# A change to a kernel

A Trainium2 kernel in raw Bass. Each change is traced through the code before it is run; then its result is given, and at the end why.

## The inputs

From the reference program:

~~~python
kernel_name = 'mk_metaformer_d4_conv_nchw256_r2_1d916c'
~~~

The reference program's inputs, by name, type and shape:

~~~text
x: float32 [8, 128, 32, 32]
L0_conv_w_off: float32 [27, 128, 3, 3]
L0_conv_b_off: float32 [27]
L0_conv_w_conv: float32 [128, 1152]
L0_ffn_gate_w: float32 [128, 8]
L0_ffn_gate_b: float32 [8]
L0_ffn_W1: float32 [8, 128, 256]
L0_ffn_b1: float32 [8, 256]
L0_ffn_W2: float32 [8, 256, 128]
L0_ffn_b2: float32 [8, 128]
L1_conv_weight: float32 [128, 128, 3, 3]
L1_conv_bias: float32 [128]
L1_ffn_W_gat: float32 [128, 16]
L1_ffn_att_src: float32 [4, 4]
L1_ffn_att_dst: float32 [4, 4]
L1_ffn_b_gat: float32 [16]
L1_ffn_ln_gamma: float32 [16]
L1_ffn_ln_beta: float32 [16]
L1_ffn_W1: float32 [4, 128, 256]
L1_ffn_b1: float32 [4, 256]
L1_ffn_W2: float32 [4, 256, 128]
L1_ffn_b2: float32 [4, 128]
L1_ffn_edge_index: int32 [2, 524288]
L2_conv_W_in: float32 [128, 512]
L2_conv_conv_w: float32 [256, 1, 4]
L2_conv_conv_b: float32 [256]
L2_conv_W_x: float32 [256, 40]
L2_conv_W_dt: float32 [8, 256]
L2_conv_b_dt: float32 [256]
L2_conv_A_log: float32 [256, 16]
L2_conv_D: float32 [256]
L2_conv_W_out: float32 [256, 128]
L2_ffn_router_w: float32 [8, 128]
L2_ffn_w1: float32 [8, 128, 128]
L2_ffn_b1: float32 [8, 128]
L2_ffn_w2: float32 [8, 128, 128]
L2_ffn_b2: float32 [8, 128]
L3_conv_W: float32 [128, 128, 3, 3]
L3_ffn_gate_w: float32 [128, 8]
L3_ffn_gate_b: float32 [8]
L3_ffn_w1: float32 [8, 128, 512]
L3_ffn_b1: float32 [8, 512]
L3_ffn_w2: float32 [8, 512, 128]
L3_ffn_b2: float32 [8, 128]
~~~

## The kernel

This version passes the check below. Parts that the changes do not touch are left out, as marked.

~~~python
from contextlib import ExitStack
import numpy as np
import concourse.bass as bass
from concourse import mybir
FP32 = mybir.dt.float32
I32 = mybir.dt.int32
U32 = mybir.dt.uint32
BF16 = mybir.dt.bfloat16
ALU = mybir.AluOpType
ACT = mybir.ActivationFunctionType
AX = mybir.AxisListType
P = 128
IMAGES, SIDE = 8, 32
POS = SIDE * SIDE
TOKENS = IMAGES * POS
BLK = 512
BLOCKS = TOKENS // BLK
TILES = TOKENS // P
PADDED = SIDE + 2
TAPS = 9
HUGE = 1.0e30
class Link:
    def __init__(self, eng, sem, base=0, apart=False):
        self.eng, self.sem, self.base, self.n, self.apart = eng, sem, base, 0, apart
    def __call__(self, ins):
        self.n += 1
        ins.then_inc(self.sem, 1)
        self.eng.wait_ge(self.sem, self.base + self.n)
        if self.apart:
            self.eng.nop(nofuse=True)
class Core:
    def __init__(self, nc, a, ctx):
        self.nc, self.a, self.ctx, self.sems = nc, a, ctx, []
        self.x = ctx.enter_context(nc.sbuf_tensor("x_act", [P, TOKENS], FP32))
        self.pad = ctx.enter_context(nc.sbuf_tensor("normed", [P, IMAGES * PADDED * PADDED], FP32))
        self.ident = ctx.enter_context(nc.sbuf_tensor("identity", [P, P], FP32))
        self.ones = ctx.enter_context(nc.sbuf_tensor("ones_row", [1, P], FP32))
        self.mean = ctx.enter_context(nc.sbuf_tensor("mean_matrix", [P, P], FP32))
        self.scores = ctx.enter_context(nc.sbuf_tensor("scores", [P, TILES, 4], FP32))
        self.pair = [ctx.enter_context(nc.psum_tensor(f"banks{i}", [P, 2 * BLK], FP32)) for i in range(4)]
        self.bank = [self.pair[i // 2][:, (i % 2) * BLK:(i % 2 + 1) * BLK] for i in range(8)]
    def sem(self, name):
        self.sems.append(self.nc.alloc_semaphore(name=name))
        return self.sems[-1]
# ... lines 45 to 48 left out
    def image(self, b):
        return self.pad[:, :].rearrange("p (b y x) -> p b y x", b=IMAGES, y=PADDED)[:, b, :, :]
# ... lines 51 to 55 left out
        def _(sp):
            for b in range(IMAGES):
                sp.dma_start(K.x[:, b * POS:(b + 1) * POS], a["x"][b].rearrange("c y x -> c (y x)")).then_inc(x_in, 16)
            sp.dma_start(K.ident[:, :], a["identity"]).then_inc(const, 16)
            sp.wait_ge(x_in, 16 * IMAGES)
            sp.wait_ge(const, 16)
        @block.vector
        def _(dve):
            dve.memset(K.mean[:, :], 1.0 / P)
            dve.memset(K.ones[:, :], 1.0)
# ... lines 66 to 70 left out
        def _(sp):
            for b in range(IMAGES):
                sp.dma_start(a["out"][b].rearrange("c y x -> c (y x)"), K.x[:, b * POS:(b + 1) * POS]).then_inc(stored, 16)
            sp.wait_ge(stored, 16 * IMAGES)
def layernorm(K, tag, eps, padded):
    nc = K.nc
    sem = lambda name: K.sem(f"{tag}_{name}")
# ... lines 78 to 87 left out
    def grid(t):
        return t.rearrange("p (y x) -> p y x", x=SIDE) if padded else t
    with ExitStack() as ctx:
        sq = [ctx.enter_context(nc.sbuf_tensor(f"{tag}_sq{h}", [P, BLK], FP32)) for h in range(TURN)]
        row = ctx.enter_context(nc.sbuf_tensor(f"{tag}_row", [1, TOKENS], FP32))
        deal = ctx.enter_context(nc.sbuf_tensor(f"{tag}_deal", [P, TILES + 1], FP32))
        mean, var, scale = K.bank[0:4], K.bank[4:8], K.bank[0:4]
        with nc.Block() as block:
            @block.sync
            def _(sp):
                sp.wait_ge(row_ready, BLOCKS)
                sp.dma_start(deal[:, 0:TILES], row[:, :].rearrange("o (p t) -> o p t", p=P)).then_inc(dealt, 16)
                sp.wait_ge(inverted, 1)
                sp.dma_start(row[:, :].rearrange("o (p t) -> o p t", p=P), deal[:, 0:TILES]).then_inc(gathered, 16)
# ... lines 102 to 129 left out
            def _(dve):
# ... lines 131 to 135 left out
                with dve.Fori(0, BLOCKS // TURN) as i:
                    for h in range(TURN):
                        dve.wait_ge(mean_ready, i * TURN + h + 1)
                        dve.tensor_tensor(view(i, h), grid(K.x[:, columns(i, h)]), grid(mean[h][:, :]), ALU.subtract).then_inc(centred, 1)
                dve.wait_ge(rooted, 1)
                dve.reciprocal(deal[:, 0:TILES], deal[:, 0:TILES]).then_inc(inverted, 1)
                with dve.Fori(0, BLOCKS // TURN) as i:
                    for h in range(TURN):
                        dve.wait_ge(spread, i * TURN + h + 1)
                        dve.tensor_tensor(view(i, h), view(i, h), grid(scale[h][:, :]), ALU.mult).then_inc(normed, 1)
# ... lines 146 to 149 left out
        last = pe.matmul(out, weights[:, t, :], rhs, start=(t == 0), stop=(t == TAPS - 1))
    return last
def conv_residual(K, tag, weight, bias=None):
    nc = K.nc
    loaded, w_ready, conv_done, added = K.sem(tag + "_w_loaded"), K.sem(tag + "_w_ready"), K.sem(tag + "_conv_done"), K.sem(tag + "_added")
    chain = K.sem(tag + "_chain")
    extreme, reduced = K.sem(tag + "_extreme"), K.sem(tag + "_reduced")
    with ExitStack() as ctx:
        w = ctx.enter_context(nc.sbuf_tensor(tag + "_w", [P, TAPS, P], FP32))
        bt = ctx.enter_context(nc.sbuf_tensor(tag + "_bias", [P, 1], FP32))
        s = ctx.enter_context(nc.sbuf_tensor(tag + "_scales", [P, 8], FP32))
        acc = K.bank[0:2]
        with nc.Block() as block:
            @block.sync
            def _(sp):
                sp.dma_start(w[:, :, :], weight).then_inc(loaded, 16)
                if bias is not None:
                    sp.dma_start(bt[:, :], bias).then_inc(loaded, 16)
            @block.gpsimd
            def _(pool):
                if bias is not None:
                    pool.wait_ge(extreme, 1)
                    pool.partition_all_reduce(s[:, 2:4], s[:, 0:2], P, bass.bass_isa.ReduceOp.max).then_inc(reduced, 1)
            @block.tensor
            def _(pe):
                pe.wait_ge(w_ready, 1)
                with pe.Fori(0, IMAGES) as i:
                    for h in range(2):
                        pe.wait_ge(added, i * 2 + h + 1)
                        conv_taps(pe, K, i, h, acc[h][:, :], w).then_inc(conv_done, 1)
            @block.vector
            def _(dve):
                dve.wait_ge(loaded, 16 if bias is None else 32)
                if bias is None:
                    dve.memset(bt[:, :], 0.0).then_inc(w_ready, 1)
                    dve.wait_ge(w_ready, 1)
                else:
                    link = Link(dve, chain)
                    flat = w[:, :, :].rearrange("p t o -> p (t o)")
                    link(dve.tensor_reduce(s[:, 0:1], flat, AX.X, ALU.max))
                    link(dve.tensor_reduce(s[:, 1:2], flat, AX.X, ALU.min))
                    dve.tensor_scalar(s[:, 1:2], s[:, 1:2], -1.0, None, ALU.mult).then_inc(extreme, 1)
                    dve.wait_ge(reduced, 1)
                    magic = 12582912.0
                    link(dve.tensor_tensor(s[:, 4:5], s[:, 2:3], s[:, 3:4], ALU.add))
                    link(dve.tensor_scalar(s[:, 4:5], s[:, 4:5], 1.0 / 255.0, None, ALU.mult))
                    link(dve.reciprocal(s[:, 6:7], s[:, 4:5]))
                    link(dve.tensor_tensor(s[:, 5:6], s[:, 2:3], s[:, 6:7], ALU.mult))
                    link(dve.tensor_scalar(s[:, 5:6], s[:, 5:6], -1.0, 255.0, ALU.mult, ALU.add))
                    link(dve.tensor_scalar(s[:, 5:6], s[:, 5:6], 0.0, 255.0, ALU.max, ALU.min))
                    link(dve.tensor_scalar(s[:, 5:6], s[:, 5:6], magic, -magic, ALU.add, ALU.add))
                    link(dve.tensor_scalar(flat, flat, s[:, 6:7], s[:, 5:6], ALU.mult, ALU.add))
                    link(dve.tensor_scalar(flat, flat, 0.0, 255.0, ALU.max, ALU.min))
                    link(dve.tensor_scalar(flat, flat, magic, -magic, ALU.add, ALU.add))
                    dve.tensor_scalar(flat, flat, s[:, 5:6], s[:, 4:5], ALU.subtract, ALU.mult).then_inc(w_ready, 1)
                dve.sem_inc(added, 2)
                with dve.Fori(0, IMAGES) as i:
                    for h in range(2):
# ... lines 208 to 363 stand in the diff
    link(dve.tensor_tensor(tmp, v, wide(top), ALU.is_equal))
    link(dve.tensor_tensor(tmp, tmp, idx, ALU.mult))
    link(dve.tensor_reduce(m, tmp, AX.X, ALU.min))
    link(dve.tensor_tensor(hot, idx, wide(m), ALU.is_equal))
def moe(K, tag, E, F, kind, names):
    nc, a = K.nc, K.a
    C = F // P
    STEPS = E * C
    w1d, b1d, w2d, b2d, gwd, gbd = [a[n] if n else None for n in names]
    s = lambda n: K.sem(f"{tag}_{n}")
    loaded = s("loaded")
    R = 3 * E
    with ExitStack() as ctx:
        sb = lambda n, shape, dt=FP32: ctx.enter_context(nc.sbuf_tensor(f"{tag}_{n}", shape, dt))
        gT, g16 = sb("gT", [R, TOKENS]), sb("g16", [R, TOKENS], BF16)
        L = sb("L", [P, TILES, E])
        w1 = sb("w1", [P, E, F])
        b1, b2 = sb("b1", [P, STEPS]), sb("b2", [R, P])
        pick32, pick = sb("pick32", [R, E]), sb("pick", [R, E], BF16)
        wload, w2_in, pick_in, pick_ready = s("weights_in"), s("w2_in"), s("pick_in"), s("pick_ready")
        with ExitStack() as inner:
            sc = lambda n, shape: inner.enter_context(nc.sbuf_tensor(f"{tag}_{n}", shape, FP32))
            gw, gb = sc("gw", [P, E]), sc("gb", [P, E])
            idx, tmp, hot1, hot2, p, p2 = [sc(n, [P, TILES, E]) for n in ("idx", "tmp", "hot1", "hot2", "p", "p2")]
            m, m1, m2, den = [sc(n, [P, TILES]) for n in ("m", "m1", "m2", "den")]
            parts = sc("parts", [P, TILES, 3, E])
            coarse, middle = [inner.enter_context(nc.sbuf_tensor(f"{tag}_{n}", [P, TILES, E], BF16)) for n in ("coarse", "middle")]
            hot3 = sc("hot3", [P, TILES, 3, E]) if kind == "first" else None
            hotT = sc("hotT", [R, TOKENS]) if kind == "first" else None
            zero = sc("zero", [R, 1]) if kind == "first" else None
            logits, shifted, exped, chain = s("logits"), s("shifted"), s("exped"), s("chain")
            gated, turned, copied, idx_in = s("gated"), s("turned"), s("copied"), s("idx_in")
            wide = lambda t: t[:, :].unsqueeze(2).broadcast_to([P, TILES, E])
            turns = [(parts, gT)] + ([(hot3, hotT)] if kind == "first" else [])
            with nc.Block() as block:
                @block.sync
                def _(sp):
                    if kind != "given":
                        sp.dma_start(gw[:, :], gwd).then_inc(loaded, 16)
                    sp.dma_start(idx[:, :, :], a[f"index{E}"]).then_inc(idx_in, 16)
# ... lines 404 to 409 left out
                    sp.dma_start(pick32[:, :], a[f"pick{E}"]).then_inc(pick_in, 16)
                @block.tensor
                def _(pe):
                    if kind != "given":
                        pe.wait_ge(loaded, 16)
                        for t in range(TILES):
                            last = pe.matmul(K.bank[0][:, t * E:(t + 1) * E], K.pad[:, t * P:(t + 1) * P], gw[:, :], start=True, stop=True)
# ... lines 417 to 419 left out
                    for src, _ in turns:
                        for g in range(BLOCKS):
# ... lines 422 to 425 left out
                            last.then_inc(turned, 1)
                            n += 1
                @block.scalar
                def _(act):
                    act.wait_ge(shifted, 1)
                    act.activation(p[:, :, :], tmp[:, :, :], ACT.Exp).then_inc(exped, 1)
                    n = 0
                    for _, dst in turns:
                        for g in range(BLOCKS):
                            act.wait_ge(turned, n + 1)
                            act.copy(dst[:, g * BLK:(g + 1) * BLK], K.bank[1 + n % 2][0:R, :]).then_inc(copied, 1)
                            n += 1
# ... lines 438 to 510 left out
        gate_spread, hid_ready, act_done, hid_gated, y_ready, added, ychain = (
            s("gate_spread"), s("hidden_ready"), s("activated"), s("hidden_gated"), s("y_ready"), s("added"), s("ychain"))
        LAG = 2
        with nc.Block() as block:
            @block.sync
            def _(sp):
                sp.dma_start(w2[:, :, :], w2d.rearrange("e (c f) d -> f (e c) d", f=P)).then_inc(w2_in, 16)
            @block.tensor
            def _(pe):
# ... lines 520 to 522 left out
                with pe.Fori(0, IMAGES) as i:
                    for h in range(2):
                        n = i * 2 + h
                        cols = bass.ds(i * POS + h * BLK, BLK)
# ... lines 527 to 541 left out
            def _(act):
                if kind != "first":
                    act.preload_act_table_set("gelu_and_others")
                act.wait_ge(wload, 16 * 5)
                with act.Fori(0, IMAGES) as i:
                    for h in range(2):
                        n = i * 2 + h
                        for k in range(STEPS):
                            act.wait_ge(hid_ready, n * STEPS + k + 1)
                            act.activation(hid[k % 3][:, :], h_bank[k % 3][:, :], ACT.Relu if kind == "first" else ACT.Gelu, bias=b1[:, k:k + 1]).then_inc(act_done, 1)
            @block.vector
            def _(dve):
# ... lines 554 to 556 left out
                with dve.Fori(0, IMAGES) as i:
                    for h in range(2):
# ... lines 559 to 565 left out
                        blk = K.x[:, bass.ds(i * POS + h * BLK, BLK)]
# ... lines 567 to 584 left out
D_INNER, D_STATE, D_CONV, DT_RANK = 256, 16, 4, 8
# ... lines 586 to 588 left out
DT_ROWS = 96
ROWS = DT_ROWS + DT_RANK
# ... lines 591 to 597 left out
def state_space(K, tag):
    nc, a = K.nc, K.a
    sem = lambda name: K.sem(f"{tag}_{name}")
# ... lines 601 to 605 left out
    loaded, const_ready, diag_ready, chain = sem("loaded"), sem("const_ready"), sem("diag_ready"), sem("chain_act")
    xm_made, conv_made, rows_made, dt_made, gate_made, out_made = [
        sem(n) for n in ("xm_made", "conv_made", "rows_made", "dt_made", "gate_made", "out_made")]
    xm_ready, raw_ready, xs_ready, rows_ready, logged, dt_ready = [
        sem(n) for n in ("xm_ready", "raw_ready", "xs_ready", "rows_ready", "logged", "dt_ready")]
    coarse_ready, remnant_ready, finer_ready, split_done = [sem(n) for n in ("coarse_ready", "remnant_ready", "finer_ready", "split_done")]
    gate_ready, sg_ready, y_gated, out_added = [sem(n) for n in ("gate_ready", "sg_ready", "y_gated", "out_added")]
    rows_stored, dtx_ready, fed, decay_ready, scanned, carried = [
        sem(n) for n in ("rows_stored", "dtx_ready", "fed", "decay_ready", "scanned", "carried")]
    c_spread, weighted_dve, weighted_pool, summed_dve, summed_pool, y_out = [
        sem(n) for n in ("c_spread", "weighted_dve", "weighted_pool", "summed_dve", "summed_pool", "y_out")]
# ... lines 617 to 626 left out
    with ExitStack() as ctx:
        sb = lambda n, shape, dt=FP32: ctx.enter_context(nc.sbuf_tensor(f"{tag}_{n}", shape, dt))
# ... lines 629 to 635 left out
        rest, remnant = sb("rest", [ROWS, POS]), sb("remnant", [DT_ROWS, POS])
        pick = sb("pick", [DT_ROWS, 2 * D_STATE], BF16)
        parts = [sb(f"parts{j}", [DT_ROWS, POS], BF16) for j in range(2)]
# ... lines 639 to 645 left out
        y_bank, c_bank, bank = K.bank[4:6], K.bank[6], K.bank[7]
        both = lambda t: t[:, :].unsqueeze(1).broadcast_to([P, HALVES, BLK])
        piece = lambda c: slice(c * BLK, (c + 1) * BLK)
        grid = lambda t: t.rearrange("p (y x) -> p y x", x=SIDE)
# ... lines 650 to 1048 left out
LANE = 128
CHUNK = P * LANE
EC = EDGES // CHUNK
# ... lines 1052 to 1054 left out
ROW = HEADS * (1 + EXPERTS1)
STATE = HEADS * (2 + EXPERTS1)
NODE_BITS, EDGE_BITS, LANE_BITS = 13, 19, 7
# ... lines 1058 to 1073 left out
    low = 1 << bit
# ... lines 1075 to 1083 left out
        last = dve.tensor_tensor(b[:, :, d, :, 1, :], x, z, ALU.min if d else ALU.max)
# ... lines 1085 to 1087 left out
    sem = lambda name: K.sem(f"{tag}_{name}")
    loaded, steps, turned, moved = sem("edges_loaded"), sem("steps"), sem("turned"), sem("moved")
# ... lines 1090 to 1098 left out
            def _(sp):
                for j in range(2):
                    sp.dma_start(raw[j][:, :], a["L1_ffn_edge_index"][j].rearrange("(p f) -> p f", p=P)).then_inc(loaded, 16)
                sp.dma_start(sign[:, :], a["sort_sign"]).then_inc(loaded, 16)
                sp.wait_ge(zeros_made, 1)
                for table in tables:
                    n, width = EDGES // P // ZERO_ROWS, ZERO_ROWS * table.shape[1]
                    sp.dma_start(table.rearrange("(p n e) f -> p n (e f)", p=P, n=n), zeros[:, 0:width].unsqueeze(1).broadcast_to([P, n, width])).then_inc(cleared, 16)
                sp.wait_ge(cleared, 16 * len(tables))
            @block.gpsimd
            def _(pool):
                pool.memset(zeros, 0.0).then_inc(zeros_made, 1)
# ... lines 1111 to 1141 left out
            def _(act):
                cur, turns = 0, 0
                for what, layout, bit, direction, k in plan:
                    if what == "turn":
                        for q in (2, 3):
                            act.wait_ge(turned, 4 * turns + q + 1)
                            move(act, True, layout, k, q, keys[1 - cur]).then_inc(moved, 1)
                        turns += 1
                    cur = 1 - cur
# ... lines 1151 to 1183 left out
def graph_attention(K, tag):
    nc, a = K.nc, K.a
    sem = lambda name: K.sem(f"{tag}_{name}")
    dram = lambda n, shape: nc.dram_tensor(f"{tag}_{n}", shape, FP32, kind="Internal").ap()
# ... lines 1188 to 1190 left out
    with ExitStack() as ctx:
        sb = lambda n, shape, dt=FP32: ctx.enter_context(nc.sbuf_tensor(f"{tag}_{n}", shape, dt))
        count, first, end = sb("count", [P, TILES]), sb("first", [P, TILES]), sb("end", [P, TILES])
# ... lines 1194 to 1196 left out
        with ExitStack() as outer:
# ... lines 1198 to 1201 left out
            with ExitStack() as inner:
                keys = [inner.enter_context(nc.sbuf_tensor(f"{tag}_keys{j}", [P, COLS], FP32)) for j in range(2)]
# ... lines 1204 to 1211 left out
        sb = lambda n, shape, dt=FP32: ctx.enter_context(K.nc.sbuf_tensor(f"{tag}_{n}", shape, dt))
        self.src_idx, self.dstf, self.node_rows, self.dst_rows = src_idx, dstf, node_rows, dst_rows
        self.idx = [sb(f"idx{j}", [P, LANE + 1], I32) for j in range(2)]
        self.rows = [sb(f"rows{j}", [P, LANE, HEADS, 1 + EXPERTS1]) for j in range(2)]
        self.begin = [sb(f"begin{j}", [P, HEADS]) for j in range(2)]
        self.idx_ready = K.sem(f"{tag}_idx_ready")
        self.rows_in, self.first_in = [[K.sem(f"{tag}_{n}{j}") for j in range(2)] for n in ("rows_in", "first_in")]
# ... lines 1219 to 1222 left out
        pool.indirect_dma_start(out=self.begin[j][:, :], out_offset=None, in_=self.dst_rows,
                                in_offset=bass.IndirectOffsetOnAxis(ap=self.idx[j][:, LANE:LANE + 1], axis=0)).then_inc(self.first_in[j], 16)
# ... lines 1225 to 1231 left out
def count_edges(K, tag, keys, lo, src_idx, dstf, count, first, end, chunks, sources):
    nc, a = K.nc, K.a
    sem = lambda name: K.sem(f"{tag}_{name}")
    chain, loaded, hot_ready, hot_used, bank_free, added, summed = sem("chain"), sem("loaded"), sem("hot_ready"), sem("hot_used"), sem("bank_free"), sem("added"), sem("summed")
    all_ones, counted_real, chunks_known = sem("all_ones"), sem("counted_real"), sem("chunks_known")
    G = 16
# ... lines 1238 to 1240 left out
        sb = lambda n, shape, dt=FP32: ctx.enter_context(nc.sbuf_tensor(f"{tag}_{n}", shape, dt))
        hi = keys
        iota, below = sb("iota", [P, P]), sb("below", [P, P])
        ones, zero = sb("ones", [P, P]), sb("zero", [P, TILES])
# ... lines 1245 to 1249 left out
            def _(sp):
                sp.dma_start(iota[:, :], a["column_number"]).then_inc(loaded, 16)
                sp.dma_start(below[:, :], a["strictly_below"]).then_inc(loaded, 16)
            @block.gpsimd
            def _(pool):
                for j in range(2):
                    pool.wait_ge(sources.idx_ready, j + 1)
                    pool.nop(nofuse=True)
                    sources.gather(pool, j)
# ... lines 1259 to 1331 left out
    sem = lambda name: K.sem(f"{tag}_{name}")
    loaded, made, chain, stored = sem("loaded"), sem("made"), sem("chain"), sem("stored")
    HE = HEADS * EXPERTS1
    with ExitStack() as ctx:
        sb = lambda n, shape, dt=FP32: ctx.enter_context(nc.sbuf_tensor(f"{tag}_{n}", shape, dt))
# ... lines 1337 to 1340 left out
            def _(sp):
                sp.dma_start(w[:, :], a["L1_ffn_W_gat"]).then_inc(loaded, 16)
                sp.dma_start(att[:, :, :], a["L1_ffn_att"]).then_inc(loaded, 16)
                sp.wait_ge(chain, 6)
                sp.dma_start(node_rows.rearrange("(t p) f -> p t f", p=P), h[:, :, :, :].rearrange("p t a b -> p t (a b)")).then_inc(stored, 16)
                sp.dma_start(dst_rows.rearrange("(t p) f -> p t f", p=P), adst[:, :, :]).then_inc(stored, 16)
                sp.wait_ge(stored, 16 * 2)
            @block.tensor
            def _(pe):
                pe.wait_ge(loaded, 32)
                for t in range(TILES):
                    last = pe.matmul(K.pair[0][:, t * HE:(t + 1) * HE], K.pad[:, t * P:(t + 1) * P], w[:, :], start=True, stop=True)
                last.then_inc(made, 1)
# ... lines 1354 to 1367 left out
    sem = lambda name: K.sem(f"{tag}_{name}")
    chain, placed = sem("chain"), sem("placed")
    with ExitStack() as ctx:
        t = ctx.enter_context(nc.sbuf_tensor(f"{tag}_t", [P, TILES], FP32))
        idx = ctx.enter_context(nc.sbuf_tensor(f"{tag}_idx", [P, TILES], I32))
        with nc.Block() as block:
            @block.vector
            def _(dve):
                link = Link(dve, chain)
                link(dve.tensor_scalar(t[:, :], count[:, :], 0.0, float(SCAT_SKIP), ALU.is_equal, ALU.mult))
                link(dve.tensor_tensor(idx[:, :], t[:, :], first[:, :], ALU.add))
            @block.gpsimd
            def _(pool):
                pool.wait_ge(chain, 2)
                for n in range(TILES):
                    pool.indirect_dma_start(out=dst_at_start, out_offset=bass.IndirectOffsetOnAxis(ap=idx[:, n:n + 1], axis=0),
                                            in_=adst[:, n, :], in_offset=None, bounds_check=EDGES - 1, oob_is_err=False).then_inc(placed, 16)
                pool.wait_ge(placed, 16 * TILES)
def edge_pass(K, tag, dstf, dst_at_start, edge_rows, runs, chunks, sources):
    nc = K.nc
    sem = lambda name: K.sem(f"{tag}_{name}")
    W = 1 + EXPERTS1
    rows, begin, rows_in, first_in = sources.rows, sources.begin, sources.rows_in, sources.first_in
    start_in, used, chain = [sem("start_in0"), sem("start_in1")], sem("used"), sem("chain")
    exp_in, exp_out, stored = sem("exp_in"), sem("exp_out"), [sem("stored0"), sem("stored1")]
    with ExitStack() as ctx:
        sb = lambda n, shape, dt=FP32: ctx.enter_context(nc.sbuf_tensor(f"{tag}_{n}", shape, dt))
# ... lines 1395 to 1501 left out
    sem = lambda name: K.sem(f"{tag}_{name}")
    turned, taken, chain, exp_in, exp_out, back, laid, stored = (
        sem("turned"), sem("taken"), sem("chain"), sem("exp_in"), sem("exp_out"), sem("back"), sem("laid"), sem("stored"))
# ... lines 1505 to 1507 left out
        top, sums, firsts, lasts = t
# ... lines 1509 to 1564 left out
            def _(sp):
                sp.wait_ge(laid, 2)
                sp.dma_start(run_rows.rearrange("(c p) a -> p c a", p=P), runs[:, :, 0:2, :].rearrange("p c s a -> p c (s a)")).then_inc(stored, 16)
                sp.wait_ge(stored, 16)
def node_scores(K, tag, count, first, end, h, asrc, adst, edge_rows, run_rows):
    nc, a = K.nc, K.a
    sem = lambda name: K.sem(f"{tag}_{name}")
    chain, loaded, idx_ready, ends_in, runs_in, exp_in, exp_out, root_in, root_out = [
        sem(n) for n in ("chain", "loaded", "idx_ready", "ends_in", "runs_in", "exp_in", "exp_out", "root_in", "root_out")]
    W, HE = 1 + EXPERTS1, HEADS * EXPERTS1
    with ExitStack() as ctx:
        sb = lambda n, shape, dt=FP32: ctx.enter_context(nc.sbuf_tensor(f"{tag}_{n}", shape, dt))
# ... lines 1577 to 1585 left out
            def _(sp):
                sp.dma_start(gat[:, :, :], a["L1_ffn_gat"]).then_inc(loaded, 16)
            @block.gpsimd
            def _(pool):
                pool.wait_ge(idx_ready, 2)
                for t in range(TILES):
                    pool.indirect_dma_start(out=er[:, t, :, :].rearrange("p a b -> p (a b)"), out_offset=None, in_=edge_rows,
                                            in_offset=bass.IndirectOffsetOnAxis(ap=end_idx[:, t:t + 1], axis=0)).then_inc(ends_in, 16)
                    pool.indirect_dma_start(out=cr[:, t, :, :, :].rearrange("p s a b -> p (s a b)"), out_offset=None, in_=run_rows,
                                            in_offset=bass.IndirectOffsetOnAxis(ap=run_idx[:, t:t + 1], axis=0)).then_inc(runs_in, 16)
            @block.scalar
            def _(act):
                act.wait_ge(exp_in, 1)
                act.activation(w[:, :, :, :], w[:, :, :, :], ACT.Exp).then_inc(exp_out, 1)
                act.wait_ge(root_in, 1)
                act.activation(stat2[:, :], stat2[:, :], ACT.Sqrt, bias=epsilon[:, 0:1], scale=1.0 / HE).then_inc(root_out, 1)
# ... lines 1602 to 1655 left out
        K = Core(nc, a, ctx)
# ... lines 1657 to 1681 left out
    w_off, b_off = v["L0_conv_w_off"].transpose(1, 2, 3, 0).reshape(P, TAPS, 3 * TAPS), v["L0_conv_b_off"]
# ... lines 1683 to 1685 left out
    for to, src, at in ((DY_ROWS, 0, y), (DX_ROWS, TAPS, x), (MASK_ROWS, 2 * TAPS, 0 * x)):
# ... lines 1687 to 1727 left out
~~~

## The check

Each version is built for the chip and then run in the instruction-level simulator with its race detector on. The run must end, and the outputs must be finite and agree with the reference within bounds. A version can fail by a data race, a semaphore race, a deadlock, NaN or inf, wrong values, a read of memory that it has not written, or a refusal by the build. The simulator fills memory that was never written with NaN and refuses most reads of bytes that still belong to an earlier tile.

## Change 1, to the kernel above

~~~diff
--- before.py
+++ after.py
@@ -208,156 +208,258 @@
                         dve.wait_ge(conv_done, i * 2 + h + 1)
                         blk = K.x[:, bass.ds(i * POS + h * BLK, BLK)]
                         dve.scalar_tensor_tensor(blk, acc[h][:, :], bt[:, 0:1], blk, ALU.add, ALU.add).then_inc(added, 1)
-MASK_ROWS, DY_ROWS, DX_ROWS, OFF_ROWS = 0, 32, 64, 96
+DY_ROWS, DX_ROWS, MASK_ROWS, OFF_ROWS = 0, TAPS, 2 * TAPS, 3 * TAPS
 CHUNKS = POS // P
+ANCHORS = SIDE + 1
+CORNERS = 4
 def deformable(K, tag):
     nc, a = K.nc, K.a
     sem = lambda name: K.sem(f"{tag}_{name}")
-    STEPS = 2 * TAPS
-    LAG = 2
-    ZS = 3
-    ZW = TAPS * P // ZS
-    ZN = CHUNKS * ZS
-    loaded = sem("loaded")
-    img_ready, off_made, off_ready, sig_ready = sem("img_ready"), sem("off_made"), sem("off_ready"), sem("sig_ready")
-    z_made, z_copied = sem("z_made"), [sem("z_copied_scalar"), sem("z_copied_vector")]
-    bc_ready, ax_ready, abs_done, masked = sem("bc_ready"), sem("ax_ready"), sem("abs_done"), sem("masked")
-    coarse_ready, rest_ready, middle_ready, fine_ready, grouped, pick_ready = (
-        sem("coarse_ready"), sem("rest_ready"), sem("middle_ready"), sem("fine_ready"), sem("grouped"), sem("pick_ready"))
-    b_ready, used, added, chain = sem("b_ready"), sem("used"), sem("added"), sem("chain")
+    SLOTS = 4
+    N = IMAGES * CHUNKS
+    HALF = CHUNKS // 2
+    GROUP = 2
+    IMAGE_STORES = 16 * CORNERS * CHUNKS
+    GATHERS = 16 * TAPS
+    table = nc.dram_tensor(f"{tag}_table", (IMAGES * ANCHORS * ANCHORS, CORNERS * P), FP32, kind="Internal").ap()
+    loaded, zero_made, bordered = sem("loaded"), sem("zero_made"), sem("bordered")
+    img_ready, off_conved, off_flat, off_made, off_taken, masked, idx_ready, weights = (
+        sem("img_ready"), sem("off_conved"), sem("off_flat"), sem("off_made"), sem("off_taken"), sem("masked"), sem("idx_ready"), sem("weights"))
+    tok_turned, tok_out, table_in = sem("tok_turned"), sem("tok_out"), sem("table_in")
+    rows_in = [sem(f"rows_in{r}") for r in range(SLOTS)]
+    scaled, low_done, summed, turned, z_out, conved, added, chain = (
+        sem("scaled"), sem("low_done"), sem("summed"), sem("turned"), sem("z_out"), sem("conved"), sem("added"), sem("chain"))
     with ExitStack() as ctx:
-        sb = lambda n, shape: ctx.enter_context(nc.sbuf_tensor(f"{tag}_{n}", shape, FP32))
+        sb = lambda n, shape, dt=FP32: ctx.enter_context(nc.sbuf_tensor(f"{tag}_{n}", shape, dt))
         w_off, w_conv = sb("w_off", [P, TAPS, OFF_ROWS]), sb("w_conv", [P, TAPS * P])
-        b_off, base = sb("b_off", [OFF_ROWS, 1]), sb("base", [OFF_ROWS, POS])
-        neg_qy, neg_qx = sb("neg_qy", [P, CHUNKS]), sb("neg_qx", [P, 1])
-        img, off, z = sb("img", [P, POS]), sb("off", [OFF_ROWS, POS]), sb("z", [P, CHUNKS, TAPS * P])
-        sb16 = lambda n, shape: ctx.enter_context(nc.sbuf_tensor(f"{tag}_{n}", shape, BF16))
-        rest, rows = sb("rest", [OFF_ROWS, POS]), sb16("rows", [3 * 32, 3, POS])
-        parts = [sb16(n, [OFF_ROWS, POS]) for n in ("coarse", "middle", "fine")]
-        pick = sb16("pick", [3 * 32, 32])
-        hats = [sb(f"hats{j}", [P, CHUNKS, BLK]) for j in range(3)]
-        hx = [sb(f"hx{j}", [P, BLK]) for j in range(2)]
-        hxm = [sb(f"hxm{j}", [P, BLK]) for j in range(2)]
-        acc, dy_bank, dx_bank, m_bank = K.bank[0:2], K.bank[2:4], K.bank[4:6], K.bank[6]
-        off_bank = [K.bank[7], K.bank[6]]
-        z_bank = K.bank[2:6]
+        neg_qy, neg_qx, b_off = sb("neg_qy", [P, CHUNKS]), sb("neg_qx", [P, 1]), sb("b_off", [P, OFF_ROWS])
+        base, zero = sb("base", [P, CHUNKS, OFF_ROWS]), sb("zero", [ANCHORS, P])
+        img, flat = sb("img", [P, POS]), sb("flat", [OFF_ROWS, POS])
+        tok = sb("tok", [P, CHUNKS, P])
+        rows = [sb(f"rows{r}", [P, TAPS, CORNERS, P]) for r in range(SLOTS)]
+        sums = [sb(f"sums{j}", [P, TAPS, P]) for j in range(2)]
+        zt = [sb(f"zt{j}", [P, TAPS, GROUP * P]) for j in range(2)]
+        off = sb("off", [P, CHUNKS, OFF_ROWS])
+        mask = sb("mask", [P, CHUNKS, TAPS])
+        clip, near, over, dist = [sb(n, [P, CHUNKS, 2 * TAPS]) for n in ("clip", "near", "over", "dist")]
+        whole = sb("whole", [P, CHUNKS, 2 * TAPS], I32)
+        hat0, hat1 = sb("hat0", [P, CHUNKS, 2 * TAPS]), sb("hat1", [P, CHUNKS, 2 * TAPS])
+        line = sb("line", [P, CHUNKS, TAPS])
+        idx = [sb(f"idx{j}", [P, CHUNKS * TAPS], I32) for j in range(2)]
+        w_top = [sb(f"w_top{j}", [P, CHUNKS, TAPS, 2]) for j in range(2)]
+        eight, ninth = K.pair[0][:, :].rearrange("p (t n) -> p t n", n=P), K.bank[2][:, 0:P]
+        out_bank, tok_bank, off_conv = K.bank[3][:, 0:GROUP * P], K.bank[4], K.bank[5][0:OFF_ROWS, :]
+        off_bank = K.bank[6][:, 0:CHUNKS * OFF_ROWS].rearrange("p (k r) -> p k r", r=OFF_ROWS)
+        w_low = [K.bank[7][:, j * 256:j * 256 + CHUNKS * TAPS * 2].rearrange("p (k t x) -> p k t x", t=TAPS, x=2) for j in range(2)]
         with nc.Block() as block:
             @block.sync
             def _(sp):
                 for to, src in ((w_off, "L0_conv_w_off"), (w_conv, "L0_conv_w_conv")):
                     sp.dma_start(to[:, :, :] if to is w_off else to[:, :], a[src]).then_inc(loaded, 16)
-                for to, src in ((b_off, "L0_conv_b_off"), (base, "position_rows"), (neg_qy, "neg_qy"), (neg_qx, "neg_qx")):
+                for to, src in ((neg_qy, "neg_qy"), (neg_qx, "neg_qx")):
                     sp.dma_start(to[:, :], a[src]).then_inc(loaded, 16)
-                with sp.Fori(0, IMAGES) as i:
-                    sp.wait_ge(fine_ready, i + 1)
-                    sp.wait_ge(used, i * STEPS + 3)
-                    for q in range(3):
-                        for m in range(3):
-                            sp.dma_start(rows[32 * m:32 * m + 32, q, :], parts[m][32 * q:32 * q + 32, :]).then_inc(grouped, 16)
+                sp.dma_start(b_off[:, :], a["L0_conv_b_off"].rearrange("r o -> o r").broadcast_to([P, OFF_ROWS])).then_inc(loaded, 16)
+                grid = table.rearrange("(b y x) (c d) -> b y x c d", y=ANCHORS, x=ANCHORS, d=P)
+                sp.wait_ge(zero_made, 1)
+                for c in range(CORNERS):
+                    dy, dx = c // 2, c % 2
+                    blank = lambda n: zero[0:n, :].unsqueeze(1).broadcast_to([n, IMAGES, P])
+                    sp.dma_start(grid[:, dy * SIDE, :, c, :].rearrange("b x d -> x b d"), blank(ANCHORS)).then_inc(bordered, 16)
+                    sp.dma_start(grid[:, 1 - dy:1 - dy + SIDE, dx * SIDE, c, :].rearrange("b y d -> y b d"), blank(SIDE)).then_inc(bordered, 16)
+                for b in range(IMAGES):
+                    for q in range(HALF):
+                        sp.wait_ge(tok_out, b * HALF + q + 1)
+                        for k in (2 * q, 2 * q + 1):
+                            for c in range(CORNERS):
+                                y0, x0 = 4 * k + 1 - c // 2, 1 - c % 2
+                                sp.dma_start(grid[b, y0:y0 + 4, x0:x0 + SIDE, c, :], tok[:, k, :]).then_inc(table_in, 16)
+            @block.gpsimd
+            def _(pool):
+                pool.memset(zero[:, :], 0.0).then_inc(zero_made, 1)
+                pool.wait_ge(bordered, 16 * 2 * CORNERS)
+                for n in range(N):
+                    b, k, r = n // CHUNKS, n % CHUNKS, n % SLOTS
+                    if k == 0:
+                        pool.wait_ge(idx_ready, b + 1)
+                        pool.wait_ge(table_in, (b + 1) * IMAGE_STORES)
+                    if n >= SLOTS:
+                        pool.wait_ge(summed, n - SLOTS + 1)
+                    pool.nop(nofuse=True)
+                    for t in range(TAPS):
+                        pool.indirect_dma_start(out=rows[r][:, t, :, :].rearrange("p c d -> p (c d)"), out_offset=None, in_=table,
+                                                in_offset=bass.IndirectOffsetOnAxis(ap=idx[b % 2][:, k * TAPS + t:k * TAPS + t + 1], axis=0)).then_inc(rows_in[r], 16)
             @block.tensor
             def _(pe):
-                pe.wait_ge(loaded, 96)
-                pe.wait_ge(pick_ready, 3)
-                pe.sem_inc(used, 3)
-                with pe.Fori(0, IMAGES) as i:
-                    pe.wait_ge(abs_done, i * STEPS + 2)
-                    pe.wait_ge(masked, i * STEPS)
-                    pe.nop()
-                    for h in range(2):
-                        for t in range(TAPS):
-                            rhs = K.image(i)[:, 16 * h + t // 3:16 * h + t // 3 + 16, t % 3:t % 3 + SIDE]
-                            last = pe.matmul(off_bank[h][0:OFF_ROWS, :], w_off[:, t, :], rhs, start=(t == 0), stop=(t == TAPS - 1))
-                        last.then_inc(off_made, 1)
-                    pe.wait_ge(img_ready, i + 1)
-                    for k in range(ZN):
-                        if k >= 4:
-                            pe.wait_ge(z_copied[k % 2], i * (ZN // 2) + k // 2 - 1)
-                        c, j = k // ZS, k % ZS
-                        pe.matmul(z_bank[k % 4][:, 0:ZW], img[:, c * P:(c + 1) * P], w_conv[:, j * ZW:(j + 1) * ZW], start=True, stop=True).then_inc(z_made, 1)
+                def offsets(b, h):
+                    if h or b:
+                        pe.wait_ge(off_flat, 2 * b + h)
+                    for t in range(TAPS):
+                        at = K.image(b)[:, 16 * h + t // 3:16 * h + t // 3 + 16, t % 3:t % 3 + SIDE]
+                        last = pe.matmul(off_conv, w_off[:, t, :], at, start=(t == 0), stop=(t == TAPS - 1))
+                    last.then_inc(off_conved, 1)
+                def turn_offsets(b, h):
+                    pe.wait_ge(off_flat, 2 * b + h + 1)
+                    if b:
+                        pe.wait_ge(off_taken, b)
+                    for k in range(HALF):
+                        at = (h * HALF + k) * P
+                        last = pe.transpose(off_bank[:, h * HALF + k, :], flat[:, at:at + P], K.ident[0:OFF_ROWS, 0:OFF_ROWS])
+                    last.then_inc(off_made, 1)
+                def front(b, q):
+                    if q in (1, 2):
+                        turn_offsets(b, q - 1)
+                    if q in (0, 1):
+                        offsets(b, q)
+                    if q == 0:
+                        pe.wait_ge(img_ready, b + 1)
+                    if b * HALF + q:
+                        pe.wait_ge(tok_out, b * HALF + q)
                     for j in range(2):
-                        pe.wait_ge(z_copied[j], (i + 1) * (ZN // 2))
-                    pe.wait_ge(grouped, (i + 1) * (16 * 9))
-                    for s in range(STEPS + LAG):
-                        if s < STEPS:
-                            h, t = s // TAPS, s % TAPS
-                            cols = slice(h * BLK, (h + 1) * BLK)
-                            pe.wait_ge(abs_done, i * STEPS + s + 1)
-                            pe.wait_ge(masked, i * STEPS + s)
-                            for row, bank in ((DX_ROWS, dx_bank[s % 2]), (MASK_ROWS, m_bank), (DY_ROWS, dy_bank[s % 2])):
-                                last = pe.matmul(bank[:, :], pick[:, t:t + 1].broadcast_to([3 * 32, P]), rows[:, row // 32, cols], start=True, stop=True)
-                            last.then_inc(bc_ready, 1)
-                        if s >= LAG:
-                            m = s - LAG
-                            h, t = m // TAPS, m % TAPS
-                            if t == 0:
-                                pe.wait_ge(added, i * 2 + h + 1)
-                            pe.wait_ge(b_ready, i * STEPS + m + 1)
-                            for c in range(CHUNKS):
-                                last = pe.matmul(acc[h][:, :], z[:, c, t * P:(t + 1) * P], hats[m % 3][:, c, :], start=(t == 0 and c == 0), stop=(t == TAPS - 1 and c == CHUNKS - 1))
-                            last.then_inc(used, 1)
+                        at = (2 * q + j) * P
+                        last = pe.transpose(tok_bank[:, j * P:(j + 1) * P], img[:, at:at + P], K.ident[:, :])
+                    last.then_inc(tok_turned, 1)
+                def contract(h):
+                    pe.wait_ge(z_out, GROUP * h + GROUP)
+                    if h:
+                        pe.wait_ge(added, h)
+                    for t in range(TAPS):
+                        last = pe.matmul(out_bank, w_conv[:, t * P:(t + 1) * P], zt[h % 2][:, t, :], start=(t == 0), stop=(t == TAPS - 1))
+                    last.then_inc(conved, 1)
+                pe.wait_ge(loaded, 80)
+                for q in range(HALF):
+                    front(0, q)
+                for n in range(N):
+                    b, k = n // CHUNKS, n % CHUNKS
+                    if k < HALF and b + 1 < IMAGES:
+                        front(b + 1, k)
+                    pe.wait_ge(summed, n + 1)
+                    if n:
+                        pe.wait_ge(z_out, n)
+                    for t in range(TAPS):
+                        to = eight[:, t, :] if t < TAPS - 1 else ninth
+                        last = pe.transpose(to, sums[n % 2][:, t, :], K.ident[:, :])
+                    last.then_inc(turned, 1)
+                    if n % GROUP == 0 and n:
+                        contract(n // GROUP - 1)
+                contract(N // GROUP - 1)
             @block.scalar
             def _(act):
-                act.wait_ge(loaded, 96)
                 act.preload_act_table_set("sigmoid_and_others")
-                act.sem_inc(abs_done, 2)
-                with act.Fori(0, IMAGES) as i:
-                    act.wait_ge(off_ready, i * 2 + 2)
-                    act.activation(off[MASK_ROWS:MASK_ROWS + TAPS, :], off[MASK_ROWS:MASK_ROWS + TAPS, :], ACT.Sigmoid).then_inc(sig_ready, 1)
-                    act.wait_ge(sig_ready, i + 1)
-                    act.wait_ge(grouped, i * (16 * 9))
-                    act.copy(parts[0][:, :], off[:, :]).then_inc(coarse_ready, 1)
-                    for k in range(0, ZN, 2):
-                        if k == ZN // 4:
-                            act.wait_ge(rest_ready, i + 1)
-                            act.copy(parts[1][:, :], rest[:, :]).then_inc(middle_ready, 1)
-                        c, j = k // ZS, k % ZS
-                        act.wait_ge(z_made, i * ZN + k + 1)
-                        act.copy(z[:, c, j * ZW:(j + 1) * ZW], z_bank[k % 4][:, 0:ZW]).then_inc(z_copied[0], 1)
-                    for s in range(STEPS):
-                        act.wait_ge(bc_ready, i * STEPS + s + 1)
-                        act.wait_ge(used, i * STEPS + s + 1)
-                        act.activation(hx[s % 2][:, :], dx_bank[s % 2][:, :], ACT.Abs, bias=neg_qx[:, 0:1]).then_inc(ax_ready, 1)
-                        for c in range(CHUNKS):
-                            last = act.activation(hats[s % 3][:, c, :], dy_bank[s % 2][:, :], ACT.Abs, bias=neg_qy[:, c:c + 1])
-                        last.then_inc(abs_done, 1)
+                def tokens(b, q):
+                    if q in (0, 1):
+                        act.wait_ge(off_conved, 2 * b + q + 1)
+                        if b and q == 0:
+                            act.wait_ge(off_made, 2 * b)
+                        act.copy(flat[:, q * BLK:(q + 1) * BLK], off_conv).then_inc(off_flat, 1)
+                    act.wait_ge(tok_turned, b * HALF + q + 1)
+                    if b and q == 0:
+                        act.wait_ge(table_in, b * IMAGE_STORES)
+                    act.copy(tok[:, 2 * q:2 * q + 2, :].rearrange("p k c -> p (k c)"), tok_bank[:, 0:2 * P]).then_inc(tok_out, 1)
+                def masks(b):
+                    act.wait_ge(off_taken, b + 1)
+                    if b:
+                        act.wait_ge(weights, b)
+                    act.activation(mask[:, :, :], off[:, :, MASK_ROWS:MASK_ROWS + TAPS], ACT.Sigmoid).then_inc(masked, 1)
+                def turned_out(n):
+                    h = n // GROUP
+                    act.wait_ge(turned, n + 1)
+                    if h >= 2:
+                        act.wait_ge(conved, h - 1)
+                    at = slice((n % GROUP) * P, (n % GROUP + 1) * P)
+                    act.copy(zt[h % 2][:, 0:TAPS - 1, at], eight)
+                    act.copy(zt[h % 2][:, TAPS - 1, at], ninth).then_inc(z_out, 1)
+                for q in range(HALF):
+                    tokens(0, q)
+                masks(0)
+                for n in range(N):
+                    b, k, r = n // CHUNKS, n % CHUNKS, n % SLOTS
+                    if k < HALF and b + 1 < IMAGES:
+                        tokens(b + 1, k)
+                    if k == HALF and b + 1 < IMAGES:
+                        masks(b + 1)
+                    if k == 0:
+                        act.wait_ge(weights, b + 1)
+                    act.wait_ge(rows_in[r], (n // SLOTS + 1) * GATHERS)
+                    for t in range(TAPS):
+                        for x in range(2):
+                            last = act.mul(rows[r][:, t, x, :], rows[r][:, t, x, :], w_top[b % 2][:, k, t, x:x + 1])
+                    last.then_inc(scaled, 1)
+                    if n:
+                        turned_out(n - 1)
+                turned_out(N - 1)
             @block.vector
             def _(dve):
-                dve.wait_ge(loaded, 96)
-                dve.sem_inc(added, 2)
-                for m in range(3):
-                    dve.tensor_copy(pick[32 * m:32 * m + 32, :], K.ident[32 * m:32 * m + 32, 32 * m:32 * m + 32]).then_inc(pick_ready, 1)
-                def residual(i, h):
-                    dve.wait_ge(used, i * STEPS + (h + 1) * TAPS + 3)
-                    blk = K.x[:, bass.ds(i * POS + h * BLK, BLK)]
-                    dve.tensor_tensor(blk, blk, acc[h][:, :], ALU.add).then_inc(added, 1)
-                with dve.Fori(0, IMAGES) as i:
-                    link = Link(dve, chain, i * 2 * STEPS)
-                    dve.tensor_copy(img[:, :].rearrange("p (y x) -> p y x", x=SIDE), K.image(i)[:, 1:1 + SIDE, 1:1 + SIDE]).then_inc(img_ready, 1)
-                    for h in range(2):
-                        cols = slice(h * BLK, (h + 1) * BLK)
-                        dve.wait_ge(off_made, i * 2 + h + 1)
-                        dve.scalar_tensor_tensor(off[:, cols], off_bank[h][0:OFF_ROWS, :], b_off[:, 0:1], base[:, cols], ALU.add, ALU.add).then_inc(off_ready, 1)
-                    dve.wait_ge(coarse_ready, i + 1)
-                    dve.tensor_tensor(rest[:, :], off[:, :], parts[0][:, :], ALU.subtract).then_inc(rest_ready, 1)
-                    dve.wait_ge(middle_ready, i + 1)
-                    dve.tensor_tensor(parts[2][:, :], rest[:, :], parts[1][:, :], ALU.subtract).then_inc(fine_ready, 1)
-                    for k in range(1, ZN, 2):
-                        c, j = k // ZS, k % ZS
-                        dve.wait_ge(z_made, i * ZN + k + 1)
-                        dve.tensor_copy(z[:, c, j * ZW:(j + 1) * ZW], z_bank[k % 4][:, 0:ZW]).then_inc(z_copied[1], 1)
-                    for s in range(STEPS):
-                        j = s % 2
-                        dve.wait_ge(ax_ready, i * STEPS + s + 1)
-                        link(dve.tensor_scalar(hx[j][:, :], hx[j][:, :], -1.0, 0.0, ALU.add, ALU.min))
-                        dve.wait_ge(b_ready, i * STEPS + s)
-                        dve.tensor_tensor(hxm[j][:, :], hx[j][:, :], m_bank[:, :], ALU.mult).then_inc(masked, 1)
-                        dve.wait_ge(masked, i * STEPS + s + 1)
-                        dve.wait_ge(abs_done, i * STEPS + s + 3)
-                        link(dve.tensor_scalar(hats[s % 3][:, :, :], hats[s % 3][:, :, :], -1.0, 0.0, ALU.add, ALU.min))
-                        dve.tensor_tensor(hats[s % 3][:, :, :], hats[s % 3][:, :, :], hxm[j][:, :].unsqueeze(1).broadcast_to([P, CHUNKS, BLK]), ALU.mult).then_inc(b_ready, 1)
-                        if s == TAPS:
-                            residual(i, 0)
-                    residual(i, 1)
+                link = Link(dve, chain)
+                def take_image(b):
+                    if b:
+                        dve.wait_ge(tok_turned, b * HALF)
+                    dve.tensor_copy(img[:, :].rearrange("p (y x) -> p y x", x=SIDE), K.image(b)[:, 1:1 + SIDE, 1:1 + SIDE]).then_inc(img_ready, 1)
+                take_image(0)
+                dve.wait_ge(loaded, 80)
+                dve.tensor_scalar(base[:, :, DY_ROWS:DY_ROWS + TAPS], neg_qy[:, :].unsqueeze(2).broadcast_to([P, CHUNKS, TAPS]), -1.0, None, ALU.mult)
+                dve.tensor_scalar(base[:, :, DX_ROWS:DX_ROWS + TAPS], neg_qx[:, :].unsqueeze(2).broadcast_to([P, CHUNKS, TAPS]), -1.0, None, ALU.mult)
+                link(dve.memset(base[:, :, MASK_ROWS:MASK_ROWS + TAPS], 0.0))
+                link(dve.tensor_tensor(base[:, :, :], base[:, :, :], b_off[:, :].unsqueeze(1).broadcast_to([P, CHUNKS, OFF_ROWS]), ALU.add))
+                def places(b):
+                    j = b % 2
+                    at = off[:, :, 0:2 * TAPS]
+                    y, x = slice(DY_ROWS, DY_ROWS + TAPS), slice(DX_ROWS, DX_ROWS + TAPS)
+                    dve.wait_ge(off_made, 2 * b + 2)
+                    if b:
+                        dve.wait_ge(masked, b)
+                    dve.tensor_tensor(off[:, :, :], off_bank, base[:, :, :], ALU.add).then_inc(off_taken, 1)
+                    dve.wait_ge(off_taken, b + 1)
+                    link(dve.tensor_scalar(clip[:, :, :], at, -2.0, float(SIDE + 1), ALU.max, ALU.min))
+                    link(dve.tensor_copy(whole[:, :, :], clip[:, :, :]))
+                    link(dve.tensor_copy(near[:, :, :], whole[:, :, :]))
+                    link(dve.tensor_tensor(over[:, :, :], near[:, :, :], clip[:, :, :], ALU.is_gt))
+                    link(dve.tensor_tensor(near[:, :, :], near[:, :, :], over[:, :, :], ALU.subtract))
+                    link(dve.tensor_scalar(near[:, :, :], near[:, :, :], -1.0, float(SIDE - 1), ALU.max, ALU.min))
+                    link(dve.scalar_tensor_tensor(line[:, :, :], near[:, :, y], float(ANCHORS), near[:, :, x], ALU.mult, ALU.add))
+                    if b >= 2:
+                        dve.wait_ge(rows_in[SLOTS - 1], (b - 1) * (CHUNKS // SLOTS) * GATHERS)
+                    first = float(b * ANCHORS * ANCHORS + ANCHORS + 1)
+                    dve.tensor_scalar(idx[j][:, :].rearrange("p (k t) -> p k t", t=TAPS), line[:, :, :], first, None, ALU.add).then_inc(idx_ready, 1)
+                    link(dve.tensor_tensor(dist[:, :, :], at, near[:, :, :], ALU.subtract))
+                    dve.scalar_tensor_tensor(hat0[:, :, :], dist[:, :, :], -1.0, dist[:, :, :], ALU.mult, ALU.max)
+                    link(dve.tensor_scalar(over[:, :, :], dist[:, :, :], -1.0, None, ALU.add))
+                    dve.tensor_scalar(hat0[:, :, :], hat0[:, :, :], -1.0, 0.0, ALU.add, ALU.min)
+                    link(dve.scalar_tensor_tensor(hat1[:, :, :], over[:, :, :], -1.0, over[:, :, :], ALU.mult, ALU.max))
+                    link(dve.tensor_scalar(hat1[:, :, :], hat1[:, :, :], -1.0, 0.0, ALU.add, ALU.min))
+                    dve.wait_ge(masked, b + 1)
+                    dve.tensor_tensor(hat0[:, :, y], hat0[:, :, y], mask[:, :, :], ALU.mult)
+                    link(dve.tensor_tensor(hat1[:, :, y], hat1[:, :, y], mask[:, :, :], ALU.mult))
+                    if b >= 2:
+                        dve.wait_ge(scaled, (b - 1) * CHUNKS)
+                    for to, hy in ((w_top[j][:, :, :, :], hat0), (w_low[j], hat1)):
+                        for n, hx in enumerate((hat0, hat1)):
+                            last = dve.tensor_tensor(to[:, :, :, n], hy[:, :, y], hx[:, :, x], ALU.mult)
+                    last.then_inc(weights, 1)
+                def residual(h):
+                    dve.wait_ge(conved, h + 1)
+                    blk = K.x[:, h * GROUP * P:(h + 1) * GROUP * P]
+                    dve.tensor_tensor(blk, blk, out_bank, ALU.add).then_inc(added, 1)
+                places(0)
+                take_image(1)
+                for n in range(N):
+                    b, k, r = n // CHUNKS, n % CHUNKS, n % SLOTS
+                    if k == 0:
+                        dve.wait_ge(weights, b + 1)
+                    dve.wait_ge(rows_in[r], (n // SLOTS + 1) * GATHERS)
+                    low = rows[r][:, :, 2:4, :]
+                    dve.tensor_tensor(low, low, w_low[b % 2][:, k, :, :].unsqueeze(3).broadcast_to([P, TAPS, 2, P]), ALU.mult).then_inc(low_done, 1)
+                    dve.wait_ge(low_done, n + 1)
+                    dve.wait_ge(scaled, n + 1)
+                    if n >= 2:
+                        dve.wait_ge(turned, n - 1)
+                    dve.tensor_reduce(sums[n % 2][:, :, :], rows[r][:, :, :, :].rearrange("p t c d -> p t d c"), AX.X, ALU.add).then_inc(summed, 1)
+                    if k == HALF and b + 1 < IMAGES:
+                        places(b + 1)
+                        if b + 2 < IMAGES:
+                            take_image(b + 2)
+                    if n % GROUP == 1 and n > GROUP:
+                        residual(n // GROUP - 1)
+                residual(N // GROUP - 1)
 def first_match(dve, link, hot, v, top, idx, tmp, m):
     n = v.shape[2]
     wide = lambda t: t.unsqueeze(2).broadcast_to([P, v.shape[1], n])
~~~

### Trace

1. Inventory, in diff order.
 - Constants: offset rows are packed at 0, 9 and 18, so `OFF_ROWS` = 27. `ANCHORS` = 33, `CORNERS` = 4.
 - Setup: the DRAM `table` has 8·33·33 rows of 512 floats. The semaphores are new, with `SLOTS` = 4, N = 64, HALF = 4 and GROUP = 2.
 - Buffers: `rows` in 4 slots, `sums` and `zt` in pairs, `off`, the weight tiles, and `idx` in pairs. Banks 0-1 hold `eight`, 2 `ninth`, 3 `out_bank`, 4 `tok_bank`, 5 `off_conv`, 6 `off_bank`, 7 `w_low`.
 - Sync: loads, zero borders, table stores. Pool: memset and gathers into `rows[r]`.
 - Tensor: offset conv, offset turning, token turning, corner-sum turning, contraction.
 - Scalar: evacuations, sigmoid, top-corner scaling, `zt` copies.
 - Vector: image copy, `places`, low-corner scaling, reduction, residual.

2. Does SBUF hold it? The core tensors take 32768 + 36992 + 512·3 + 1024 = 72320 bytes. `rows` takes 4·18432 = 73728. `zt` takes 18432, `sums` 9216, `img`, `flat` and `tok` 12288, and the weights 5580. The small tiles take about 8.7 KB. The total is near 200300 of about 212,800 bytes, which fits with more than 12 KB to spare.

3. Is the table geometry right? The image store uses `y0, x0 = 4 * k + 1 - c // 2, 1 - c % 2`. For c=0, pixel row 0 goes to anchor 1; for c=3 it goes to anchor 0. The border for dy=0 is anchor row 0 and for dy=1 row 32. Each is the one row the stores leave out, and the columns follow the same pattern. Pool waits for `bordered` at 128, which is 8 DMAs of 16. Every table byte is written before the gathers of its image. The store gives a (4,32,128) target for a (128,128) source; counts agree, and the printed lines do not show whether the builder compares shapes strictly.

4. Are the indices in range? `near` is clamped to [-1, 31] and `line` = 33·y + x. The constant added is b·1089 + 34. The minimum is b·1089 and the maximum b·1089 + 1088, so each index stays inside its image. The copy to int may round either way, and `is_gt` followed by subtract turns it into a floor.

5. Are the weights right? |dist| comes from `ALU.mult, ALU.max` with -1. Both hats are negative, so their product is positive. At 31.5, `near` is 31 and the right-hand corner reads the zero border. `base` is now built from `neg_qy` and `neg_qx`, the same for all nine taps. Whether `position_rows` carried tap shifts lies in left-out host lines, so this stays open.

6. Does the offset path order its buffers? `offsets(0,0)` raises `off_conved` to 1, scalar copies to `flat` and raises `off_flat` to 1. `front(0,1)` turns that half, then `offsets(0,1)` waits for `off_flat` 1. `front(0,2)` brings `off_made` to 2. Vector's `places(0)` waits for `off_made` 2 and raises `off_taken` to 1. Then `masks(0)`, issued by scalar before its loop, passes `wait_ge(off_taken, 1)`. The start-up therefore runs through, and `weights` reaches 1.

7. Slots and table semaphores. Gather n waits for `summed` n-3, so slot r is free. `rows_in[r]` gains 144 per use, and both readers wait for (n//4+1)·144. The next use cannot add before the reduction, which follows both waits. `table_in` gains 512 per image, and image b+1 stores need scalar's copy, which waits for the whole previous image. No mixed increments meet these waits.

8. First main-loop trips, n = 0 to 3. Scalar runs `tokens(1, n)`, scales the top corners and raises `scaled` to n+1. Vector scales the low corners, waits for `scaled` n+1, then reduces and raises `summed`. `front(1,0)` needs `img_ready` 2, supplied by `take_image(1)` after `places(0)`. `front(1,1)` turns half 0, and its `off_taken` 1 is met. `front(1,2)` completes `off_made` 4. After n = 3 scalar has raised `scaled` to 4, and `off_taken` is still 1.

9. The trip n = 4, where k = HALF and b = 0. Scalar's body runs in this order: `if k == HALF and b + 1 < IMAGES: masks(b + 1)`, then the `rows_in` wait, then the `act.mul` loop, then `last.then_inc(scaled, 1)`. `masks(1)` begins with `act.wait_ge(off_taken, b + 1)` for its own b = 1, so it needs `off_taken` ≥ 2.
 Who supplies that second increment? The only line is in `places`: `dve.tensor_tensor(off[:, :, :], off_bank, base[:, :, :], ALU.add).then_inc(off_taken, 1)`. The call `places(1)` is made at n = 4 on vector.

10. Where does vector make that call? Its body for n = 4 is: the `rows_in` wait, the low multiply, `dve.wait_ge(low_done, 5)`, `dve.wait_ge(scaled, 5)`, the `turned` wait, `tensor_reduce`, and only then `if k == HALF ...: places(b + 1)`. The fifth `scaled` increment is scalar's multiply for n = 4, which stands behind `masks(1)` in scalar's stream.
 Scalar needs `off_taken` 2 from vector, and vector needs `scaled` 5 from scalar. No other engine increments either semaphore, and each wait holds its own in-order stream. The cycle is closed on every schedule.

11. Could earlier surplus break it? `scaled` gets one increment per n with no priming `sem_inc`, so it stands at 4. `off_taken` has only the one from `places(0)`. Neither has slack. Tensor then stalls at `wait_ge(summed, 5)`, and Pool stalls for `summed` 5 before n = 8.

12. Remaining places, briefly. The contraction for h waits for `z_out` 2h+2 and `added` h, and `out_bank` is read by `residual` after `conved`. `zt` is reused after `conved` h-1. `sums` is reused after `turned` n-1. Banks 0-2 are rewritten after `z_out` n. These hold as traced. In `places`, unlinked writes such as the first `hat0` precede a linked instruction on the same strict-FIFO engine, so the later wait covers them.
 The low multiply takes one PSUM input and one SBUF input, within the PSUM rule in the Trainium skill's "PSUM — Partial Sum Buffer".

13. Weighing. The possible wrong base in step 5 and the DMA shapes in step 3 rest on unseen matters. The wait cycle at n = 4 rests wholly on printed lines, is met on every schedule, and comes before any output. The forecast is a hang between scalar and vector in the middle of the first image.

Verdict before the run: it deadlocks (chance of passing: 3 in 100).

### Result

The version deadlocked.

~~~text
DeadlockException: Deadlock detected!
simulate(): machine quiescent with 5 timeline(s) still parked — deadlock:
  Core 0: ACT waits for DVE, DVE waits for ACT.
  The program has branches, so an instruction said to be still to come may never run.
  Core 0: ACT is stuck at I-4160 (EventSemaphore, just before kernel.py:362): l0c_off_taken (Sem121) is 1 and must be >= 2. DVE I-5735 (TensorTensor, kernel.py:410) would add 1, but comes 3 instructions after I-5731, where DVE is stuck; 6 more instructions would add to it.
  Core 0: DVE is stuck at I-5731 (EventSemaphore, just before kernel.py:455): l0c_scaled (Sem132) is 4 and must be >= 5. ACT I-4180 (Activation, kernel.py:385) would add 1, but comes 19 instructions after I-4160, where ACT is stuck; 59 more instructions would add to it.
  Core 0: SP is stuck at I-542 (DMACopy, kernel.py:275): l0c_tok_out (Sem126) is 8 and must be >= 9. ACT I-4258 (TensorCopy, kernel.py:357) would add 1, but comes 88 instructions after I-4160, where ACT is stuck; 23 more instructions would add to it.
  Core 0: PL is stuck at I-993 (EventSemaphore, just before kernel.py:289): l0c_idx_ready (Sem123) is 1 and must be >= 2. DVE I-5751 (TensorScalarPtr, kernel.py:422) would add 1, but comes 11 instructions after I-5731, where DVE is stuck; 6 more instructions would add to it.
  Core 0: PE is stuck at I-2772 (EventSemaphore, just before kernel.py:340): l0c_summed (Sem134) is 4 and must be >= 5. DVE I-5732 (TensorReduce, kernel.py:455) would add 1, but comes 1 instruction after I-5731, where DVE is stuck; 59 more instructions would add to it.
~~~

## Trying a fix

Steps 9 and 10 found it: `l0c_off_taken` 1 against 2 holds ACT in `masks(1)`, and `l0c_scaled` 4 against 5 holds DVE. The fifth `scaled` increment must precede `masks(1)`, so the call moves behind the multiplies, leaving vector's order alone.

~~~diff
--- before.py
+++ after.py
@@ -376,6 +376,4 @@
                     if k < HALF and b + 1 < IMAGES:
                         tokens(b + 1, k)
-                    if k == HALF and b + 1 < IMAGES:
-                        masks(b + 1)
                     if k == 0:
                         act.wait_ge(weights, b + 1)
@@ -385,4 +383,6 @@
                             last = act.mul(rows[r][:, t, x, :], rows[r][:, t, x, :], w_top[b % 2][:, k, t, x:x + 1])
                     last.then_inc(scaled, 1)
+                    if k == HALF and b + 1 < IMAGES:
+                        masks(b + 1)
                     if n:
                         turned_out(n - 1)
~~~

At n = 4 scalar now raises `scaled` to 5 before waiting. Vector reduces, enters `places(1)` and raises `off_taken` to 2; its later wait for `masked` 2 is met by `masks(1)`. The `turned` 3 that the reduction needs rests on `z_out` 2, already given at n = 2. No count or buffer changes. The remaining risk is wrong values: `base` may have lost tap shifts that stood in `position_rows`, whose host lines are left out. Chance of passing: 77 in 100.

The patched version passed the check.

The pass confirms that the cycle is gone and that the outputs agree with the reference; the patched version was not run on a chip. The patch cures the fault: scalar raises `scaled` before it waits for `off_taken`. It gives up issuing `masks(b + 1)` ahead of the multiplies of the trip with `k == HALF` and their `rows_in` wait.

## Why change 1 failed

The deciding rule comes from the code and the message: each engine's stream stops at an unmet wait, and neither semaphore has another supplier. Before the change, scalar's Sigmoid waited for `off_ready`, which vector raised ahead of its step loop, so it needed no step of the same image. The Trainium skill's "Debugging Trainium Hangs" lists unsatisfiable semaphore waits as a hang cause, so a chip would hang too (not run).

The trace in hindsight. Steps 9 and 10 decided it. Step 11 is false in part: "Pool stalls for `summed` 5 before n = 8". At n = 8, k is 0, so Pool first meets `pool.wait_ge(idx_ready, b + 1)`; the message shows it parked there, at 1 against 2. Its tensor claim, `summed` 5, is right. Step 1's "The semaphores are new" is too wide: `loaded`, `img_ready`, `off_made`, `masked`, `added` and `chain` stand on removed lines as well.

Step 3's doubt about the (4,32,128) store is settled: the failing version built and ran past the first of those stores, since SP was parked waiting for `tok_out` 9, behind the stores of images 0 and 1. Step 5's doubt about `base`, which rested on left-out host lines, is settled as far as the check goes: the patched version leaves `base` as the change wrote it, and its outputs agree with the reference within bounds.

To carry over. When two engines wait for each other's counts, compare where each wait and each increment stands in its stream: a wait put ahead of one engine's increment must not need work that the other engine issues only after waiting for that increment.
